# Two chained attention layers with group normalization, residuals and split-precision matmuls

A Trainium2 kernel in raw Bass, and a series of changes to it. Each change is traced through the code, then its result is given.

`layer0` normalizes each of eight batches and runs eight-head attention and a projection into `x1_dram`; `layer1` then runs single-head attention over `x1_dram` and adds a `gamma`-scaled result to it. Operands are split into high and low parts so that several matmuls sum to one product in PSUM. In `layer1` every engine runs its own loop over `B`: `tensor` does matmuls and transposes, `scalar` the exponentials and high parts, `vector` the maxima, low parts and outputs, `sync` the loads and `gpsimd` the stores. Buffers such as `x_res`, `o_sb` and `x_sb` have two slots, chosen by `j % 2` or `k % 2`. Order between engines comes from semaphores; apart from those of the setup, their counts grow by a fixed amount per batch and are waited for with formulas in `b`.

## The inputs

The reference program's inputs, by name, type and shape:

~~~text
x: float32 [8, 512, 32, 32]
L0_conv_gn_scale: float32 [512]
L0_conv_gn_bias: float32 [512]
L0_conv_qkv_w: float32 [1536, 512]
L0_conv_qkv_b: float32 [1536]
L0_conv_proj_w: float32 [512, 512]
L0_conv_proj_b: float32 [512]
L1_conv_Wq: float32 [64, 512]
L1_conv_bq: float32 [64]
L1_conv_Wk: float32 [64, 512]
L1_conv_bk: float32 [64]
L1_conv_Wv: float32 [512, 512]
L1_conv_bv: float32 [512]
L1_conv_gamma: float32 [1]
~~~

## The kernel

This version passes the check below. Parts that the changes do not touch are left out, as marked.

~~~python
from contextlib import ExitStack
import concourse.bass as bass
from concourse import mybir
F32 = mybir.dt.float32
F32R = mybir.dt.float32r
I32 = mybir.dt.int32
ALU = mybir.AluOpType
ACT = mybir.ActivationFunctionType
AX_X = mybir.AxisListType.X
P = 128
B, C, N = 8, 512, 1024
KC = C // P
BANK = 512
HALVES = N // BANK
HEADS, HD = 8, 64
PAIRS = HEADS // 2
QT = N // P
KT = N // P
UNIT = 4
UQ = UNIT * P // 2
GROUP = 16
DQK = 64
EPS = 1e-5
S_BANK, T_BANK, O_BANK = 0, 4, 6
QK_ITEMS = 2 * PAIRS * HALVES
V_ITEMS = N // P
PJ_ITEMS = KC * HALVES
STEPS = HEADS * QT
UNITS = STEPS // UNIT
def layer0(nc, x, w_qkv, w_proj, gn_scale, gn_bias, b_qk, b_v, b_proj, eye, x1_dram):
    q_dram = [nc.dram_tensor(f"q_{p}_scratch", (C, N), F32, kind="Internal").ap() for p in ("hi", "lo")]
    k_dram = [nc.dram_tensor(f"k_{p}_scratch", (C, N), F32, kind="Internal").ap() for p in ("hi", "lo")]
    v_dram = nc.dram_tensor("v_scratch", (HEADS, N, HD), F32, kind="Internal").ap()
    with ExitStack() as ctx:
        def sb(name, shape, dt=F32):
            return ctx.enter_context(nc.sbuf_tensor(name, shape, dt))
        def sem(name):
            return ctx.enter_context(nc.semaphore(name))
        ps = ctx.enter_context(nc.psum_tensor("ps0", [P, 8, BANK], F32))
# ... lines 40 to 108 left out
        def x_tiles(b):
            return x[b].rearrange("(k p) n -> p k n", p=P)
        def split_cols(k):
            return [slice(0, BANK), slice(BANK, N)] if k == KC - 1 else [slice(0, N)]
        SPLITS = KC + 1
        def starts(b, pair):
            return b * STEPS + pair * 2 * QT, b * UNITS + pair * 4
        def over_pairs(eng, b, body):
            body(*starts(b, 0), None, 0, True, False)
            with eng.Fori(0, PAIRS - 2) as middle:
                body(*starts(b, middle + 1), b * UNITS + middle * 4 + 2, middle + 1, False, False)
            body(*starts(b, PAIRS - 1), b * UNITS + (PAIRS - 2) * 4 + 2, PAIRS - 1, False, True)
        NEWTON = 4
        GN_LINKS = 16 + 3 * NEWTON
        with nc.Block() as block:
            @block.sync
            def _(sp):
                def load_x(b):
                    for k in range(KC):
                        sp.dma_start(xb[:, k, :], x[b, k * P:(k + 1) * P, :]).then_inc(x_in[k], 16)
# ... lines 129 to 138 left out
                def load_stack(rows, e, n):
                    lo, hi = slice(0, HD), slice(HD, P)
                    dst, src = ((q_st[lo, e, :], q_dram[0]), (q_st[hi, e, :], q_dram[1]),
                                (k_hh[lo, e, :], k_dram[0]), (k_hh[hi, e, :], k_dram[0]),
                                (k_ll[lo, e, :], k_dram[1]), (k_ll[hi, e, :], k_dram[1]))[n]
                    sp.dma_start(dst.bitcast(F32), src[rows, :]).then_inc(qk_loaded[e], 16)
                def load_v(head, e):
                    sp.dma_start(v_sb[:, e, :, :], v_dram[head].rearrange("(t p) d -> p t d", p=P)).then_inc(v_loaded[e], 16)
                with sp.Fori(0, B) as b:
                    for i in range(V_ITEMS):
                        sp.wait_ge(v_done, b * V_ITEMS + i + 1)
                        sp.dma_start(v_dram[:, i * P:(i + 1) * P, :].rearrange("h p d -> p h d"),
                                     v_stage[:, i % 2, :].rearrange("p (h d) -> p h d", h=HEADS)).then_inc(v_stored[i % 2], 16)
                    v_count = sp.to_reg(b * 8 * V_ITEMS + 8 * V_ITEMS)
                    for i in range(QK_ITEMS):
# ... lines 154 to 159 left out
                        if i in (1, 2):
                            if i == 1:
                                for slot in range(2):
                                    sp.wait_ge(v_stored[slot], v_count)
                            load_v(i - 1, i - 1)
                        if 5 <= i < 11:
                            if i == 5:
                                for slot in range(2):
                                    sp.wait_ge(qk_stored[slot], b * 16 * QK_ITEMS + 64)
                            load_stack(slice(0, HD), 0, i - 5)
                    for n in range(6):
# ... lines 171 to 173 left out
                    for slot in range(2):
                        sp.wait_ge(qk_stored[slot], qk_count)
                    sp.wait_ge(h_lo_done, h_count)
                    load_x((b + 1) % B)
# ... lines 178 to 192 left out
            def _(pool):
                def move_unit(u, slot, head_pair, e, half):
                    if slot is not None:
                        pool.wait_ge(o_done, u + 1)
                    for part in range(2):
                        for c in range(2):
                            dst = ho[part][e * HD:(e + 1) * HD, bass.ds(head_pair, 1),
                                           half * BANK + c * UQ:half * BANK + (c + 1) * UQ]
                            src = o_stage[c * HD:(c + 1) * HD, slot, part:part + 1, :]
                            pool.dma_start(dst.bitcast(F32), src.bitcast(F32)).then_inc(o_moved[slot], 16)
                pool.wait_ge(w_hi_done, 1)
                nc.gpsimd.tensor_tensor(w_parts[1][2], w_raw[2], w_parts[0][2].bitcast(F32), ALU.subtract).then_inc(wv_lo_done, 1)
                with pool.Fori(0, B) as b:
                    with pool.Fori(0, PAIRS) as pair:
                        for k in range(4):
                            move_unit(b * UNITS + pair * 4 + k, k % 2, pair, k // 2, k % 2)
                    for j in range(PJ_ITEMS):
                        o, half = j // 2, j % 2
                        pool.wait_ge(pj_done, b * PJ_ITEMS + j + 1)
                        pool.dma_start(x1_dram[b, o * P:(o + 1) * P, half * BANK:(half + 1) * BANK],
                                       res[:, j, :]).then_inc(x1_stored, 16)
                pool.wait_ge(x1_stored, B * PJ_ITEMS * 16)
            @block.scalar
            def _(act):
                def weights_hi(i):
                    act.wait_ge(w_in[i], 16)
                    nc.scalar.activation(w_parts[0][i], w_raw[i], ACT.Copy, scale=HD ** -0.5 if i == 0 else 1.0
                                         ).then_inc(w_hi_done, 1)
                def exp(s, t, u_par):
                    act.wait_ge(max_done, s + 1)
                    nc.scalar.activation(pr[:, t % 2, :],
                                         ps[:, S_BANK + 2 * (t % 2):S_BANK + 2 * (t % 2) + 2, :].rearrange("p a n -> p (a n)"),
                                         ACT.Exp, bias=neg_max[:, t % 4:t % 4 + 1], scale=1.0,
                                         accum_out=row_sum[:, u_par, t % UNIT:t % UNIT + 1]).then_inc(exp_done, 1)
                def bc_copy(u, par):
                    act.wait_ge(pv_ready, u + 1)
                    nc.scalar.activation(r_bc[:, par, :], ps[:, O_BANK + par, UQ:2 * UQ], ACT.Copy).then_inc(bc_done, 1)
                def pair_steps(s0, u0, back, pair, first, last):
                    for i in range(2 * QT):
                        act.wait_ge(t_ready, 2 * s0 + 2 * i + 1)
                        nc.scalar.activation(pt[:, (i // UNIT) % 2, 0:4, (i % UNIT) * P:(i % UNIT + 1) * P],
                                             ps[:, T_BANK, :].rearrange("p (k q) -> p k q", k=4), ACT.Copy).then_inc(t_act, 1)
                        if i % UNIT == UNIT - 1 and not (first and i < UNIT):
                            bc_copy(u0 + i // UNIT - 1, (i // UNIT - 1) % 2)
                        if not (last and i == 2 * QT - 1):
                            exp(s0 + i + 1, (i + 1) % QT, ((i + 1) // UNIT) % 2)
                        if first and i == 0:
                            qk_hi(b, QK_ITEMS - 1)
                def qk_hi(b, i):
                    tile = i // 2
                    col = (tile % 2) * 4 + tile // 2
                    act.wait_ge(qkv_ready, b * (QK_ITEMS + V_ITEMS) + V_ITEMS + i + 1)
                    if i >= 2:
                        act.wait_ge(qk_stored[i % 2], b * 16 * QK_ITEMS + (i // 2) * 32)
                    nc.scalar.activation(qk_stage[0][:, i % 2, :], ps[:, i % 8, :], ACT.Identity,
                                         bias=bqk_sb[:, col:col + 1], scale=1.0).then_inc(qk_hi_done, 1)
                def split_hi(b, k):
                    act.wait_ge(gn_done, b * KC + k + 1)
                    for cols in split_cols(k):
                        nc.scalar.activation(ho[0][:, k, cols], xb[:, k, cols], ACT.Identity, bias=bias_sb[:, k:k + 1],
                                             scale=1.0).then_inc(h_hi_done, 1)
                weights_hi(2)
                for k in range(KC):
                    split_hi(0, k)
                weights_hi(0)
                weights_hi(1)
                weights_hi(3)
                with act.Fori(0, B) as b:
                    for i in range(QK_ITEMS - 1):
                        if i == QK_ITEMS - 2:
                            exp(b * STEPS, 0, 0)
                        qk_hi(b, i)
                    over_pairs(act, b, pair_steps)
                    bc_copy(b * UNITS + UNITS - 1, 1)
                    for k in range(KC):
                        if k < KC - 1:
                            act.wait_ge(pj_read, b * (KC - 1) + k + 1)
                        else:
                            act.wait_ge(pj_ready, b * PJ_ITEMS + PJ_ITEMS)
                        split_hi(b + 1, k)
            @block.vector
            def _(dve):
# ... lines 275 to 287 left out
                def norm_stats(b, k, half):
                    if half == 0:
                        dve.wait_ge(x_in[k], b * 16 + 16)
                    last = nc.vector.bn_stats(bn6[:, k, half, :], xb[:, k, half * BANK:(half + 1) * BANK])
                    if k == KC - 1 and half == 1:
                        last.then_inc(gn_chain, 1)
                def norm_chain(b, part):
                    done = [(0, 6, 10, 12 + 3 * (NEWTON - 2), 12 + 3 * NEWTON)[part]]
                    def wait():
                        done[0] += 1
                        dve.wait_ge(gn_chain, b * GN_LINKS + done[0])
# ... lines 299 to 347 left out
                def norm_apply(b, k):
                    if k == 0:
                        dve.wait_ge(gn_chain, b * GN_LINKS + GN_LINKS)
                    nc.vector.tensor_scalar(xb[:, k, :], xb[:, k, :], gn[:, k:k + 1], gn[:, 32 + k:33 + k],
                                            ALU.subtract, ALU.mult).then_inc(gn_done, 1)
                def row_max(s, t):
                    dve.wait_ge(s_ready, s + 1)
                    nc.vector.tensor_reduce(neg_max[:, t % 4:t % 4 + 1],
                                            ps[:, S_BANK + 2 * (t % 2):S_BANK + 2 * (t % 2) + 2, :].rearrange("p a n -> p (a n)"),
                                            AX_X, ALU.max, negate=True).then_inc(max_done, 1)
                def inverse_sums(exps, units, par):
                    dve.wait_ge(exp_done, exps)
                    nc.vector.reciprocal(r_inv[:], row_sum[:, par, :]).then_inc(inv_done, 1)
                    dve.wait_ge(inv_done, units)
                    rv = r_inv[:].rearrange("p (c j) -> p j c", c=2)
                    nc.vector.tensor_copy(r_rep[:].rearrange("p j (c d) -> p j c d", c=2),
                                          rv.unsqueeze(3).broadcast_to([P, 2, 2, HD])).then_inc(rep_done, 1)
                def unit_out(u, par, wait_stage, k_stage):
# ... lines 366 to 372 left out
                    nc.vector.tensor_tensor(o_stage[:, par, 1, :], r_bc[:, par, :], o_stage[:, par, 0, :].bitcast(F32),
                                            ALU.subtract).then_inc(o_done, 1)
                def pair_steps(s0, u0, back, pair, first, last):
                    for i in range(2 * QT):
# ... lines 377 to 379 left out
                        if i % UNIT == 0:
                            if not (first and m == 0):
                                inverse_sums(s0 + i, u0 + m if first else back + m + 2, (m - 1) % 2)
                            if not first:
                                unit_out(back + m, m % 2, True, (back + m - m % 2) * 32)
# ... lines 385 to 391 left out
                        if last:
# ... lines 393 to 395 left out
                            if i % UNIT != 0:
                                piece = i - i // UNIT - 1
                                if piece < 2 * KC:
                                    norm_stats(b_next, piece // 2, piece % 2)
                                else:
                                    norm_chain(b_next, piece - 2 * KC)
                    if last:
                        norm_chain(b_next, 4)
                def qk_lo(b, i):
                    tile = i // 2
                    col = (tile % 2) * 4 + tile // 2
                    dve.wait_ge(qk_hi_done, b * QK_ITEMS + i + 1)
                    nc.vector.scalar_tensor_tensor(qk_stage[1][:, i % 2, :], ps[:, i % 8, :], bqk_sb[:, col:col + 1],
                                                   qk_stage[0][:, i % 2, :].bitcast(F32), ALU.add, ALU.subtract
                                                   ).then_inc(qk_lo_done, 1)
                def split_lo(b, k):
                    for n, cols in enumerate(split_cols(k)):
                        dve.wait_ge(h_hi_done, b * SPLITS + k + n + 1)
                        nc.vector.scalar_tensor_tensor(ho[1][:, k, cols], xb[:, k, cols], bias_sb[:, k:k + 1],
                                                       ho[0][:, k, cols].bitcast(F32), ALU.add, ALU.subtract
                                                       ).then_inc(h_lo_done, 1)
                def project_out(b, j):
                    dve.wait_ge(pj_ready, b * PJ_ITEMS + j + 1)
                    nc.vector.scalar_tensor_tensor(res[:, j, :], ps[:, j, :], bproj_sb[:, j // 2:j // 2 + 1], res[:, j, :],
                                                   ALU.add, ALU.add).then_inc(pj_done, 1)
                dve.wait_ge(consts_in, 96)
                nc.vector.tensor_scalar(par[:, 0:4], par[:, 0:4], HD ** -0.5, None, ALU.mult).then_inc(setup_done, 1)
                for k in range(KC):
                    for half in range(HALVES):
                        norm_stats(0, k, half)
                for part in range(5):
# ... lines 427 to 435 left out
                with dve.Fori(0, B) as b:
                    b_next = b + 1
                    for i in range(V_ITEMS):
                        dve.wait_ge(qkv_ready, b * (QK_ITEMS + V_ITEMS) + i + 1)
                        if i >= 2:
                            dve.wait_ge(v_stored[i % 2], b * V_ITEMS * 8 + (i // 2) * 16)
                        nc.vector.tensor_tensor(v_stage[:, i % 2, :], ps[:, i % 4, :], bv_row[:], ALU.add).then_inc(v_done, 1)
                    for i in range(QK_ITEMS - 1):
                        if i == QK_ITEMS - 2:
                            row_max(b * STEPS, 0)
                        qk_lo(b, i)
                    for slot in range(2):
                        dve.wait_ge(v_stored[slot], b * V_ITEMS * 8 + V_ITEMS * 8)
                    over_pairs(dve, b, pair_steps)
                    unit_out(b * UNITS + UNITS - 1, 1, True, (b * UNITS + UNITS - 2) * 32)
# ... lines 451 to 462 left out
            def _(pe):
                THREE = ((0, 0), (0, 1), (1, 0))
                def queries_keys(b, i):
                    tile, half = i // 2, i % 2
                    col = ((tile % 2) * 4 + tile // 2) * P
                    if i < 4:
                        pe.wait_ge(v_done, b * V_ITEMS + 5 + i)
                    if i >= 8:
                        pe.wait_ge(qk_lo_done, b * QK_ITEMS + i - 7)
# ... lines 472 to 477 left out
                def scores(s, e, t):
                    for half in range(HALVES):
                        for n, k_parts in enumerate((k_hh, k_ll)):
                            last = nc.tensor.matmul(ps[:, S_BANK + 2 * (t % 2) + half, :], q_st[:, e, t * P:(t + 1) * P],
                                                    k_parts[:, e, half * BANK:(half + 1) * BANK], start=(n == 0), stop=(n == 1))
                    last.then_inc(s_ready, 1)
# ... lines 484 to 489 left out
                def sums_across(par):
                    for j in range(2):
                        last = nc.tensor.transpose(ps[:, O_BANK + par, UQ + j * P:UQ + (j + 1) * P], r_rep[:, j, :], ident[:])
                    last.then_inc(pv_ready, 1)
                def values(par, e, k_tiles):
                    for k in k_tiles:
                        for c in range(2):
                            nc.tensor.matmul(ps[c * HD:(c + 1) * HD, O_BANK + par, 0:UQ], v_sb[:, e, k, :],
                                                    pt[:, par, k, c * UQ:(c + 1) * UQ], start=(k == 0), stop=(k == KT - 1))
# ... lines 499 to 509 left out
                def pair_steps(s0, u0, back, pair, first, last):
                    for i in range(2 * QT):
# ... lines 512 to 520 left out
                        if not (first and i < UNIT):
                            k = i // UNIT - 1
                            if i % UNIT == 0:
                                pe.wait_ge(t_act, s0 + i)
                                pe.wait_ge(v_loaded[(k // 2) % 2], head_loads(s0, k // 2) * 16)
                                if not (first and k < 2):
                                    pe.wait_ge(o_done, u0 + k - 1 if first else back + k + 1)
                            values(k % 2, (k // 2) % 2, range(2 * (i % UNIT), 2 * (i % UNIT) + 2))
                            if i % UNIT == UNIT - 1:
                                pe.wait_ge(rep_done, u0 + k + 1)
                                sums_across(k % 2)
                        if last and i == 2 * QT - 1:
                            for slot in range(2):
                                pe.wait_ge(o_moved[slot], (b * UNITS + 4) * 32)
                            pe.wait_ge(exp_done, s0 + i)
                            project(0, range(0, 2))
# ... lines 537 to 549 left out
                def head_loads(s0, d):
                    return (s0 + 2 * QT * (d // 2)) // (2 * QT) + 1
                pe.wait_ge(wv_lo_done, 1)
                with pe.Fori(0, B) as b:
                    for i in range(V_ITEMS):
                        if i >= 4:
                            pe.wait_ge(v_done, b * V_ITEMS + i - 3)
                        for k in range(KC):
                            if i == 0:
                                pe.wait_ge(h_lo_done, b * SPLITS + k + 1)
                            if i == V_ITEMS // 2 and k == KC - 1:
                                pe.wait_ge(h_lo_done, b * SPLITS + SPLITS)
                            for n, (h, w) in enumerate(THREE):
# ... lines 563 to 575 left out
                    over_pairs(pe, b, pair_steps)
                    pe.wait_ge(o_done, b * UNITS + UNITS - 2)
                    pe.wait_ge(t_act, b * STEPS + STEPS)
                    values(1, 1, range(KT // 2))
# ... lines 580 to 583 left out
                    project(0, range(4, 6))
                    for slot in range(2):
                        pe.wait_ge(o_moved[slot], (b * UNITS + 4 * 2) * 32)
                    project(1, range(0, 6))
                    pe.wait_ge(o_done, b * UNITS + UNITS)
                    project(0, range(6, 8))
                    project(1, range(6, 8))
                    for k in range(2, KC):
                        for slot in range(2):
                            pe.wait_ge(o_moved[slot], (b * UNITS + 4 * (k + 1)) * 32)
                        project(k, range(PJ_ITEMS))
                    pe.wait_ge(pj_done, b * PJ_ITEMS + 1)
def layer1(nc, x1_dram, w_qk, w_v, b_qk, b_v, gamma, eye, out):
    L1_STEPS, L1_UNITS = QT, QT // UNIT
    OUTS = L1_UNITS * KC
    LAST = L1_STEPS - 1
    SPLITS = ((0, 1), (2,), (3,), ())
    with ExitStack() as ctx:
        def sb(name, shape, dt=F32):
            return ctx.enter_context(nc.sbuf_tensor(name, shape, dt))
        def sem(name):
            return ctx.enter_context(nc.semaphore(name))
        ps = ctx.enter_context(nc.psum_tensor("ps1", [P, 8, BANK], F32))
# ... lines 607 to 642 left out
        v_ready = sem("v_ready")
        qk_hi_done = sem("l1_qk_hi_done")
        qk_lo_done = sem("l1_qk_lo_done")
        stacked = sem("stacked")
        v_tmp_done = sem("v_tmp_done")
        v_hi_done = sem("v_hi_done")
        v_lo_done = sem("v_lo_done")
        s_ready = sem("l1_s_ready")
        max_done = sem("l1_max_done")
# ... lines 652 to 660 left out
        o_scaled = sem("o_scaled")
        o_done = sem("l1_o_done")
        res_in = [sem(f"res_in_{i}") for i in range(2)]
        out_stored = [sem(f"out_stored_{i}") for i in range(2)]
        with nc.Block() as block:
            @block.sync
            def _(sp):
                def load_x(b, k):
                    sp.dma_start(x_sb[:, k % 2, :], x1_dram[b, k * P:(k + 1) * P, :]).then_inc(x_in[k % 2], 16)
                def load_res(b, j):
                    half, c = j // KC, j % KC
                    sp.dma_start(x_res[:, j % 2, :], x1_dram[b, c * P:(c + 1) * P, half * BANK:(half + 1) * BANK]
                                 ).then_inc(res_in[j % 2], 16)
                sp.dma_start(raw_qk, w_qk.rearrange("(k p) o -> p k o", p=P)).then_inc(wqk_in, 16)
                for k in range(KC):
                    sp.dma_start(first_x[:, k, :], x1_dram[0, k * P:(k + 1) * P, :]).then_inc(first_x_in[k], 16)
                sp.dma_start(bqk_sb, b_qk).then_inc(consts_in, 16)
                sp.dma_start(gamma_sb, gamma.broadcast_to([P, 1])).then_inc(consts_in, 16)
                sp.dma_start(bv_row[:], b_v.broadcast_to([P, C])).then_inc(consts_in, 16)
                sp.dma_start(ident[:], eye).then_inc(consts_in, 16)
                sp.dma_start(raw_v, w_v.rearrange("(k p) o -> p k o", p=P)).then_inc(wv_in, 16)
                for j in range(2):
                    load_res(0, j)
                with sp.Fori(0, B) as b:
                    b_next = (b + 1) % B
                    for k in range(2):
                        sp.wait_ge(x_lo_done, b * KC + k + 3)
                        load_x(b_next, k)
                    for half in range(HALVES):
                        cols = slice(half * BANK, (half + 1) * BANK)
                        sp.wait_ge(qk_lo_done, b * 2 + half + 1)
                        for dst, src in ((q_st[DQK:P, cols], q_lo[:, cols]), (k_hh[0:DQK, cols], k_hh[DQK:P, cols]),
                                         (k_ll[0:DQK, cols], k_ll[DQK:P, cols])):
                            sp.dma_start(dst.bitcast(F32), src.bitcast(F32)).then_inc(stacked, 16)
                    for j in range(2, OUTS):
                        if j in (2, 3):
                            sp.wait_ge(x_lo_done, b * KC + KC + j - 1)
                            load_x(b_next, j)
                        sp.wait_ge(o_done, b * OUTS + j - 1)
                        load_res(b, j)
                    stored = sp.to_reg(b * OUTS * 8 + OUTS * 8)
                    for slot in range(2):
                        sp.wait_ge(out_stored[slot], stored)
                        load_res(b_next, slot)
                for slot in range(2):
                    sp.wait_ge(res_in[slot], B * OUTS * 8 + 16)
            @block.gpsimd
            def _(pool):
                with pool.Fori(0, B) as b:
                    for j in range(OUTS):
                        half, c = j // KC, j % KC
                        pool.wait_ge(o_done, b * OUTS + j + 1)
                        pool.dma_start(out[b, c * P:(c + 1) * P, half * BANK:(half + 1) * BANK],
                                       o_sb[:, j % 2, :]).then_inc(out_stored[j % 2], 16)
                for slot in range(2):
                    pool.wait_ge(out_stored[slot], B * OUTS * 8)
            @block.scalar
            def _(act):
                def split_hi(b_next, k):
                    act.wait_ge(x_in[k % 2], (b_next - 1) * 32 + (k // 2) * 16 + 16)
                    nc.scalar.activation(xs[0][:, k, :], x_sb[:, k % 2, :], ACT.Copy).then_inc(x_hi_done, 1)
                def v_hi(b, i):
                    act.wait_ge(v_tmp_done, b * V_ITEMS + i + 1)
                    nc.scalar.activation(vt[0][:, i, :], v_tmp[:, i % 3, :], ACT.Copy).then_inc(v_hi_done, 1)
                def exp(b, t):
                    act.wait_ge(max_done, b * L1_STEPS + t + 1)
                    nc.scalar.activation(pr[:, t % 2, :],
                                         ps[:, S_BANK + 2 * (t % 2):S_BANK + 2 * (t % 2) + 2, :].rearrange("p a n -> p (a n)"),
                                         ACT.Exp, bias=neg_max[:, t % 4:t % 4 + 1], scale=1.0,
                                         accum_out=row_sum[:, t // UNIT, t % UNIT:t % UNIT + 1]).then_inc(exp_done, 1)
                def probs_hi(b, t):
                    for j in range(2):
                        act.wait_ge(t_ready, b * 2 * L1_STEPS + 2 * t + j + 1)
                        nc.scalar.activation(pt[0][:, t // UNIT, 4 * j:4 * j + 4, (t % UNIT) * P:(t % UNIT + 1) * P],
                                             ps[:, T_BANK + j, :].rearrange("p (k q) -> p k q", k=4), ACT.Copy).then_inc(t_hi, 1)
                def bc_copy(b, unit):
                    act.wait_ge(bc_ready, b * L1_UNITS + unit + 1)
                    nc.scalar.activation(r_bc[:, unit, :], ps[:, T_BANK, :], ACT.Copy).then_inc(bc_done, 1)
                act.wait_ge(wqk_in, 16)
                nc.scalar.activation(wqk[0][:], raw_qk, ACT.Copy).then_inc(w_hi_done, 1)
                for k in range(KC):
                    act.wait_ge(first_x_in[k], 16)
                    nc.scalar.activation(xs[0][:, k, :], first_x[:, k, :], ACT.Copy).then_inc(x_hi_done, 1)
                act.wait_ge(wv_in, 16)
                nc.scalar.activation(wv[0][:], raw_v, ACT.Copy).then_inc(w_hi_done, 1)
                act.wait_ge(consts_in, 64)
                with act.Fori(0, B) as b:
                    for half in range(HALVES):
                        act.wait_ge(qk_ready, b * HALVES + half + 1)
                        for dst, rows in ((q_st, slice(0, DQK)), (k_hh, slice(DQK, P))):
                            nc.scalar.activation(dst[rows, half * BANK:(half + 1) * BANK], ps[rows, half, :], ACT.Identity,
                                                 bias=bqk_sb[rows, :], scale=1.0).then_inc(qk_hi_done, 1)
                    v_hi(b, 0)
                    v_hi(b, 1)
                    v_hi(b, 2)
                    exp(b, 0)
                    for t in range(UNIT):
                        probs_hi(b, t)
                        v_hi(b, t + 3)
                        exp(b, t + 1)
                    v_hi(b, V_ITEMS - 1)
                    bc_copy(b, 0)
                    for t in range(UNIT, L1_STEPS):
                        if t < LAST:
                            exp(b, t + 1)
                        for k in SPLITS[t - UNIT]:
                            split_hi(b + 1, k)
                        probs_hi(b, t)
                    bc_copy(b, 1)
            @block.vector
            def _(dve):
                def split_lo(b, k):
                    dve.wait_ge(x_hi_done, b * KC + k + 1)
                    nc.vector.tensor_tensor(xs[1][:, k, :], x_sb[:, k % 2, :], xs[0][:, k, :].bitcast(F32),
                                            ALU.subtract).then_inc(x_lo_done, 1)
                def v_biased(b, i):
                    dve.wait_ge(v_ready, b * V_ITEMS + i + 1)
                    if i >= 3:
                        dve.wait_ge(v_lo_done, b * V_ITEMS + i - 2)
                    nc.vector.tensor_tensor(v_tmp[:, i % 3, :], ps[:, O_BANK + i % 2, :], bv_row[:],
                                            ALU.add).then_inc(v_tmp_done, 1)
                def v_lo(b, i):
                    dve.wait_ge(v_hi_done, b * V_ITEMS + i + 1)
                    nc.vector.tensor_tensor(vt[1][:, i, :], v_tmp[:, i % 3, :], vt[0][:, i, :].bitcast(F32),
                                            ALU.subtract).then_inc(v_lo_done, 1)
                def row_max(b, t):
                    dve.wait_ge(s_ready, b * L1_STEPS + t + 1)
                    nc.vector.tensor_reduce(neg_max[:, t % 4:t % 4 + 1],
                                            ps[:, S_BANK + 2 * (t % 2):S_BANK + 2 * (t % 2) + 2, :].rearrange("p a n -> p (a n)"),
                                            AX_X, ALU.max, negate=True).then_inc(max_done, 1)
                def probs_lo(b, t):
                    for j in range(2):
                        dve.wait_ge(t_hi, b * 2 * L1_STEPS + 2 * t + j + 1)
                        dst = (slice(None), t // UNIT, slice(4 * j, 4 * j + 4), slice((t % UNIT) * P, (t % UNIT + 1) * P))
                        nc.vector.tensor_tensor(pt[1][dst], ps[:, T_BANK + j, :].rearrange("p (k q) -> p k q", k=4),
                                                pt[0][dst].bitcast(F32), ALU.subtract).then_inc(t_lo, 1)
                def inverse_sums(b, unit):
                    dve.wait_ge(exp_done, b * L1_STEPS + (unit + 1) * UNIT)
                    nc.vector.reciprocal(r_inv[:], row_sum[:, unit, :]).then_inc(inv_done, 1)
                    dve.wait_ge(inv_done, b * L1_UNITS + unit + 1)
                    nc.vector.tensor_copy(r_rep[:], r_inv[:].unsqueeze(2).broadcast_to([P, UNIT, P])).then_inc(rep_done, 1)
                def output(b, j):
                    if j % KC == 0:
                        dve.wait_ge(bc_done, b * L1_UNITS + j // KC + 1)
                    dve.wait_ge(pv_ready, b * OUTS + j + 1)
                    if j >= 2:
                        dve.wait_ge(out_stored[j % 2], b * OUTS * 8 + (j // 2) * 16)
                    else:
                        dve.wait_ge(res_in[j], b * OUTS * 8 + 16)
                    nc.vector.tensor_tensor(o_sb[:, j % 2, :], ps[:, O_BANK + j % 2, :], r_bc[:, j // KC, :],
                                            ALU.mult).then_inc(o_scaled, 1)
                    if j >= 2:
                        dve.wait_ge(res_in[j % 2], b * OUTS * 8 + (j // 2) * 16 + 16)
                    dve.wait_ge(o_scaled, b * OUTS + j + 1)
                    nc.vector.scalar_tensor_tensor(o_sb[:, j % 2, :], o_sb[:, j % 2, :], gamma_sb, x_res[:, j % 2, :],
                                                   ALU.mult, ALU.add).then_inc(o_done, 1)
                dve.wait_ge(w_hi_done, 1)
                nc.vector.tensor_tensor(wqk[1][:], raw_qk, wqk[0][:].bitcast(F32), ALU.subtract).then_inc(setup_done, 1)
                for k in range(KC):
                    dve.wait_ge(x_hi_done, k + 1)
                    nc.vector.tensor_tensor(xs[1][:, k, :], first_x[:, k, :], xs[0][:, k, :].bitcast(F32),
                                            ALU.subtract).then_inc(x_lo_done, 1)
                dve.wait_ge(w_hi_done, 2)
                nc.vector.tensor_tensor(wv[1][:], raw_v, wv[0][:].bitcast(F32), ALU.subtract).then_inc(setup_done, 1)
                dve.wait_ge(consts_in, 64)
                dve.wait_ge(setup_done, 2)
                with dve.Fori(0, B) as b:
                    for half in range(HALVES):
                        cols = slice(half * BANK, (half + 1) * BANK)
                        for n, (dst, hi, rows) in enumerate(((q_lo, q_st, slice(0, DQK)), (k_ll, k_hh, slice(DQK, P)))):
                            dve.wait_ge(qk_hi_done, b * 2 * HALVES + 2 * half + n + 1)
                            last = nc.vector.scalar_tensor_tensor(dst[rows, cols], ps[rows, half, :], bqk_sb[rows, :],
                                                                  hi[rows, cols].bitcast(F32), ALU.add, ALU.subtract)
                        last.then_inc(qk_lo_done, 1)
                    v_biased(b, 0)
                    v_biased(b, 1)
                    v_lo(b, 0)
                    v_biased(b, 2)
                    v_lo(b, 1)
                    row_max(b, 0)
                    v_lo(b, 2)
                    for t in range(UNIT):
                        v_biased(b, t + 3)
                        if t == 0:
                            row_max(b, 1)
                        probs_lo(b, t)
                        if t == UNIT - 1:
                            inverse_sums(b, 0)
                        v_lo(b, t + 3)
                        if t < UNIT - 1:
                            row_max(b, t + 2)
                    v_biased(b, V_ITEMS - 1)
                    v_lo(b, V_ITEMS - 1)
                    row_max(b, UNIT + 1)
                    for t in range(UNIT, L1_STEPS):
                        if UNIT < t < LAST:
                            row_max(b, t + 1)
                        for k in SPLITS[t - UNIT]:
                            split_lo(b + 1, k)
                        if t < LAST:
                            output(b, t - UNIT)
                        probs_lo(b, t)
                    inverse_sums(b, 1)
                    for j in range(KC - 1, OUTS):
                        output(b, j)
            @block.tensor
            def _(pe):
                THREE = ((0, 0), (0, 1), (1, 0))
                def queries_keys(b, half):
                    for k in range(KC):
                        for n, (w, h) in enumerate(THREE):
                            last = nc.tensor.matmul(ps[:, half, :], wqk[w][:, k, :], xs[h][:, k, half * BANK:(half + 1) * BANK],
                                                    start=(k == 0 and n == 0), stop=(k == KC - 1 and n == 2))
                    last.then_inc(qk_ready, 1)
                def values(b, i):
                    if i >= 2:
                        pe.wait_ge(v_tmp_done, b * V_ITEMS + i - 1)
                    for k in range(KC):
                        for n, (h, w) in enumerate(THREE):
                            last = nc.tensor.matmul(ps[:, O_BANK + i % 2, :], xs[h][:, k, i * P:(i + 1) * P], wv[w][:, k, :],
                                                    start=(k == 0 and n == 0), stop=(k == KC - 1 and n == 2))
                    last.then_inc(v_ready, 1)
                def scores(b, t):
                    if t >= 2:
                        pe.wait_ge(exp_done, b * L1_STEPS + t - 1)
                    for half in range(HALVES):
                        for n, k_parts in enumerate((k_hh, k_ll)):
                            last = nc.tensor.matmul(ps[:, S_BANK + 2 * (t % 2) + half, :], q_st[:, t * P:(t + 1) * P],
# ... lines 889 to 895 left out
                        if t > 0:
                            pe.wait_ge(t_lo, b * 2 * L1_STEPS + 2 * (t - 1) + j + 1)
                        for k in range(4):
                            last = nc.tensor.transpose(ps[:, T_BANK + j, k * P:(k + 1) * P],
                                                       pr[:, t % 2, (4 * j + k) * P:(4 * j + k + 1) * P], ident[:])
                        last.then_inc(t_ready, 1)
                def sums_across(b, unit):
                    pe.wait_ge(rep_done, b * L1_UNITS + unit + 1)
                    pe.wait_ge(t_lo, b * 2 * L1_STEPS + 2 * UNIT * (unit + 1))
                    for q in range(UNIT):
                        last = nc.tensor.transpose(ps[:, T_BANK, q * P:(q + 1) * P], r_rep[:, q, :], ident[:])
                    last.then_inc(bc_ready, 1)
                def outputs(b, j, k_tiles):
                    unit, c = j // KC, j % KC
                    if k_tiles[0] == 0:
                        if c == 0:
                            pe.wait_ge(t_lo, b * 2 * L1_STEPS + 2 * UNIT * (unit + 1))
                        if j == 0:
                            pe.wait_ge(v_lo_done, b * V_ITEMS + V_ITEMS - 1)
                        if j >= 2:
                            pe.wait_ge(o_scaled, b * OUTS + j - 1)
                    for k in k_tiles:
                        if j == 0 and k == KT - 1:
                            pe.wait_ge(v_lo_done, b * V_ITEMS + V_ITEMS)
                        for n, (v, p) in enumerate(THREE):
                            last = nc.tensor.matmul(ps[:, O_BANK + j % 2, :], vt[v][:, k, c * P:(c + 1) * P], pt[p][:, unit, k, :],
                                                    start=(k == 0 and n == 0), stop=(k == KT - 1 and n == 2))
                    if k_tiles[-1] == KT - 1:
                        last.then_inc(pv_ready, 1)
                pe.wait_ge(setup_done, 1)
                with pe.Fori(0, B) as b:
                    pe.wait_ge(x_lo_done, b * KC + KC)
                    for half in range(HALVES):
                        queries_keys(b, half)
                    pe.wait_ge(setup_done, 2)
                    values(b, 0)
                    pe.wait_ge(qk_lo_done, b * HALVES + 1)
                    values(b, 1)
                    values(b, 2)
# ... lines 935 to 946 left out
                    for t in range(UNIT, L1_STEPS):
                        if t < LAST:
                            if t > UNIT:
                                scores(b, t + 1)
                            outputs(b, t - UNIT, range(KT))
                        else:
                            outputs(b, t - UNIT, range(KT // 2))
                        transposes(b, t)
                    outputs(b, KC - 1, range(KT // 2, KT))
                    sums_across(b, 1)
                    for j in range(KC, OUTS):
                        outputs(b, j, range(KT))
                    pe.wait_ge(o_scaled, b * OUTS + OUTS - 1)
def build(nc, arrays):
    def dram_in(name):
        return nc.dram_tensor(name, arrays[name].shape, F32, kind="ExternalInput").ap()
    t = {name: dram_in(name) for name in arrays}
    out = nc.dram_tensor("out", (B, C, N), F32, kind="ExternalOutput").ap()
    x1 = nc.dram_tensor("x1_scratch", (B, C, N), F32, kind="Internal").ap()
# ... lines 966 to 972 left out
    def cols(a):
        return np.ascontiguousarray(np.asarray(a).reshape(-1, P).T)
# ... lines 975 to 996 left out
~~~

## The check

Each version is built for the chip and then run in the instruction-level simulator with its race detector on. The run must end, and the outputs must be finite and agree with the reference within bounds. A version can fail by a data race (a PSUM bank conflict among them), a semaphore race, a deadlock, NaN or inf, wrong values, a read of memory that it has not written, or a refusal by the build. The simulator fills memory that was never written with NaN and refuses most reads of bytes that still belong to an earlier tile.

## Change 1, to the kernel above

~~~diff
--- before.py
+++ after.py
@@ -850,8 +850,8 @@
                         if t < UNIT - 1:
                             row_max(b, t + 2)
                     v_biased(b, V_ITEMS - 1)
+                    row_max(b, UNIT + 1)
                     v_lo(b, V_ITEMS - 1)
-                    row_max(b, UNIT + 1)
                     for t in range(UNIT, L1_STEPS):
                         if UNIT < t < LAST:
                             row_max(b, t + 1)
@@ -863,6 +863,8 @@
                     inverse_sums(b, 1)
                     for j in range(KC - 1, OUTS):
                         output(b, j)
+                    for slot in range(2):
+                        dve.wait_ge(out_stored[slot], b * OUTS * 8 + OUTS * 8)
             @block.tensor
             def _(pe):
                 THREE = ((0, 0), (0, 1), (1, 0))
@@ -911,7 +913,7 @@
                         if c == 0:
                             pe.wait_ge(t_lo, b * 2 * L1_STEPS + 2 * UNIT * (unit + 1))
                         if j == 0:
-                            pe.wait_ge(v_lo_done, b * V_ITEMS + V_ITEMS - 1)
+                            pe.wait_ge(v_lo_done, b * V_ITEMS + V_ITEMS)
                         if j >= 2:
                             pe.wait_ge(o_scaled, b * OUTS + j - 1)
                     for k in k_tiles:
~~~

It issues `row_max(b, UNIT + 1)` ahead of the last `v_lo`, makes `outputs` wait for all `v_lo_done` counts at its start, and adds `out_stored` waits after the last `output` of a batch. Two things are to be checked: whether `scores(b, UNIT + 1)` signals `s_ready` without needing that last `v_lo`, and whether the `gpsimd` stores bring both `out_stored` semaphores to `b * OUTS * 8 + OUTS * 8`.

`row_max(b, 5)` waits for `s_ready` at `b * 8 + 6`. The printed `tensor` loop over `t` issues only `scores(b, 6)` and `scores(b, 7)`, so `scores(b, 5)` stands ahead of it, and ahead of `outputs(b, 0, ...)`. It needs `exp_done` at `b * 8 + 4`, which is `exp(b, 3)`. `scalar` issues that behind `v_hi(b, 5)`, whose source `v_biased(b, 5)` waits for `v_lo_done` at only `b * 8 + 3`. No printed wait on this path needs `v_lo(b, 7)`.

`v_lo(b, 7)` in turn needs `v_hi(b, 7)`, fed by `v_biased(b, 7)`, which stands before the moved `row_max`. It then brings `v_lo_done` to `b * 8 + 8`, so the stricter wait in `outputs` is met.

`gpsimd` issues eight stores per batch, four per slot, 16 counts each. Both `out_stored` semaphores therefore gain 64 per batch and reach `b * 64 + 64`. Each store waits only for `o_done`, and all eight `output` calls stand before the new waits, so `vector` is not holding back what it waits for.

Verdict: it passes the check.

Result: the version passed the check.

## Change 2, to the kernel above

~~~diff
--- before.py
+++ after.py
@@ -679,8 +679,6 @@
                 sp.dma_start(bv_row[:], b_v.broadcast_to([P, C])).then_inc(consts_in, 16)
                 sp.dma_start(ident[:], eye).then_inc(consts_in, 16)
                 sp.dma_start(raw_v, w_v.rearrange("(k p) o -> p k o", p=P)).then_inc(wv_in, 16)
-                for j in range(2):
-                    load_res(0, j)
                 with sp.Fori(0, B) as b:
                     b_next = (b + 1) % B
                     for k in range(2):
~~~

It removes the two `load_res(0, j)` calls that `sync` issues before its batch loop in `layer1`. Two things are to be checked: whether `res_in[j]` reaches `b * OUTS * 8 + 16` before `output(b, j)` with `j < 2` needs it in the first batch, and whether `x_res` slots 0 and 1 hold the first batch's rows when `output` adds them.

`output(0, 0)` runs `dve.wait_ge(res_in[j], b * OUTS * 8 + 16)` ahead of its multiply, so it needs `res_in[0]` at 16. Only `load_res` raises that semaphore. With the two early calls gone, the first one `sync` issues is `load_res(0, 2)`, behind `sp.wait_ge(o_done, b * OUTS + j - 1)`, which asks for 1.

`sync` does reach that wait: `x_lo_done` at 5 comes from `split_lo(1, 0)`, which `vector` issues before `output(0, 0)`. The first `o_done` count, however, comes from the add at the end of `output(0, 0)`. So `vector` holds at `res_in[0]`, 0 against 16, until `sync` loads, and `sync` holds at `o_done`, 0 against 1, until `vector` adds. Neither can move.

Slots 0 and 1 of `x_res` also have no writer for the `half` 0 columns of rows `c` 0 and 1 of batch 0, but the wait stops `vector` before the add could read them. The closing wait for 528 would likewise be short, with 8 * 4 * 16 = 512 counts, yet `sync` never gets that far.

Verdict: it deadlocks.

Result: the version deadlocked.

~~~text
DeadlockException: Deadlock detected!
simulate(): machine quiescent with 17 timeline(s) still parked — deadlock:
  Core 0: SP waits for DVE, DVE waits for SP.
  The program has branches, so an instruction said to be still to come may never run.
  Core 0: SP is stuck at I-5233 (FusedRegOps, just before kernel.py:672): l1_o_done (Sem181) is 0 and must be >= 1. DVE I-4480 (TensorScalarPtr, kernel.py:813) would add 1, but comes 1 instruction after I-4478, where DVE is stuck; 7 more instructions would add
~~~

## Change 3, to the kernel above

~~~diff
--- before.py
+++ after.py
@@ -702,8 +702,6 @@
                     for slot in range(2):
                         sp.wait_ge(out_stored[slot], stored)
                         load_res(b_next, slot)
-                for slot in range(2):
-                    sp.wait_ge(res_in[slot], B * OUTS * 8 + 16)
             @block.gpsimd
             def _(pool):
                 with pool.Fori(0, B) as b:
~~~

It removes the closing waits of `sync` on both `res_in` semaphores after the batch loop of `layer1`. Two things are to be checked: whether the two `load_res(b_next, slot)` transfers of the last batch are waited for by some engine before the kernel ends, and whether every `x_res` slot that `output` reads is covered by a `res_in` wait on `vector`.

Each `res_in[slot]` gains 16 before the loop and 64 per batch: three loads for `j` from 2 to 7, and one `load_res(b_next, slot)`. Over eight batches that is 16 + 512 = 528. The largest wait on `vector` is in `output(7, 6)` and `output(7, 7)`: 448 + 48 + 16 = 512. The last batch's `load_res(b_next, slot)` lifts each semaphore from 512 to 528, and `sync` only issues these two transfers. The closing waits of `gpsimd` are on `out_stored`, which concerns earlier stores. No engine is ordered after the final 16 counts of either semaphore.

For the reads, `output(b, j)` waits for `b * 64 + (j // 2) * 16 + 16`, giving 16, 32, 48 and 64 above `b * 64`. Those are exactly the loads of its slot in order, so every read of `x_res` is covered.

The output values are therefore intact, since nobody reads the two last transfers. The program can still end while they are in flight, with increments to `res_in` outstanding, which is a semaphore race.

Verdict: it fails with a semaphore race.

Result: the version failed with a semaphore race.

~~~text
SemaphoreRace: The program ends on core 0 but no engine of the core is ordered after these semaphore increments. Wait for each on core 0 before the program ends (a plain Pool drain also waits for Pool's own DMAs):
  semaphore $182 res_in_0: SP (I-4061) (incremented it to 528)
  semaphore $183 res_in_1: SP (I-4063) (incremented it to 528)
~~~

## Change 4, to the kernel above

~~~diff
--- before.py
+++ after.py
@@ -701,9 +701,6 @@
                     stored = sp.to_reg(b * OUTS * 8 + OUTS * 8)
                     for slot in range(2):
                         sp.wait_ge(out_stored[slot], stored)
-                        load_res(b_next, slot)
-                for slot in range(2):
-                    sp.wait_ge(res_in[slot], B * OUTS * 8 + 16)
             @block.gpsimd
             def _(pool):
                 with pool.Fori(0, B) as b:
~~~

It removes the `load_res(b_next, slot)` calls at the end of each batch and the closing `res_in` waits of `sync`. Two things are to be checked: whether `res_in[j]` reaches `b * OUTS * 8 + 16` for `j < 2` in every batch, and whether `x_res` slots 0 and 1 hold the current batch's rows when `output` first reads them.

Each `res_in[slot]` starts with 16 from the two `load_res(0, j)` calls. Batch 0 adds three loads per slot for `j` from 2 to 7, so it stands at 16 + 48 = 64. In batch 1, `output(1, 0)` waits for `1 * 64 + 16` = 80 before its multiply. The next load into slot 0 is `load_res(1, 2)`, behind `o_done` at `8 + 2 - 1` = 9.

`sync` reaches that wait, because `x_lo_done` at 9 comes from `split_lo(2, 0)`, which `vector` issues before `output(1, 0)`. Batch 0 left `o_done` at 8, and the ninth count is the add of `output(1, 0)`. `vector` therefore holds at 64 against 80 until `sync` loads, and `sync` holds at 8 against 9 until `vector` adds. The circle is closed in the second batch.

Slots 0 and 1 would also be wrong there: they hold what `load_res(0, 6)` and `load_res(0, 7)` brought, rows of batch 0. The `res_in` wait comes before the add that would read them, so the kernel stops first.

Verdict: it deadlocks.

Result: the version deadlocked.

~~~text
DeadlockException: Deadlock detected!
simulate(): machine quiescent with 17 timeline(s) still parked — deadlock:
  Core 0: DVE waits for SP, SP waits for DVE.
  The program has branches, so an instruction said to be still to come may never run.
  Core 0: DVE is stuck at I-4476 (TensorTensor, kernel.py:807): res_in_0 (Sem182) is 64 and must be >= 80. SP I-4007 (DMACopy, kernel.py:672) adds 16 on each pass of its loop, and SP is stuck in that loop at I-5231; 2 more instructions would add to it.
  Core 
~~~
